# A change to a kernel

A Trainium2 kernel in raw Bass. Each change is traced through the code before it is run; then its result is given, and at the end why.

## The inputs

From the reference program:

~~~python
kernel_name = 'mk_recurrent_d1_jaxref_r4_4041e5'
~~~

The reference program's inputs, by name, type and shape:

~~~text
L0_attn_x: float32 [8, 512, 256]
L0_attn_Wq: float32 [256, 1024]
L0_attn_Wk: float32 [256, 1024]
L0_attn_Wv: float32 [256, 1024]
L0_attn_Wg: float32 [256, 1024]
L0_attn_Wo: float32 [1024, 256]
L0_attn_bw: float32 [256, 16]
L0_attn_bb: float32 [16]
L0_attn_gkw: float32 [256, 16]
L0_attn_gkb: float32 [16]
L0_attn_qcw: float32 [1024, 1, 4]
L0_attn_qcb: float32 [1024]
L0_attn_kcw: float32 [1024, 1, 4]
L0_attn_kcb: float32 [1024]
L0_attn_vcw: float32 [1024, 1, 4]
L0_attn_vcb: float32 [1024]
L0_attn_A_log: float32 [16]
L0_attn_D_param: float32 [16]
L0_attn_dt_bias: float32 [16]
L0_attn_onorm_w: float32 [64]
L0_ffn_wqkv: float32 [2, 256, 1536]
L0_ffn_q_scale: float32 [2, 64]
L0_ffn_k_scale: float32 [2, 64]
L0_ffn_wo: float32 [2, 512, 256]
L0_ffn_ln_g: float32 [2, 256]
L0_ffn_ln_b: float32 [2, 256]
L0_ffn_w1: float32 [2, 256, 1364]
L0_ffn_b1: float32 [2, 1364]
L0_ffn_w2: float32 [2, 682, 256]
L0_ffn_b2: float32 [2, 256]
~~~

## The kernel

This version passes the check below. Parts that the changes do not touch are left out, as marked.

~~~python
import numpy as np
import concourse.bass as bass
from concourse import mybir
from contextlib import ExitStack
F32 = mybir.dt.float32
ALU = mybir.AluOpType
ACT = mybir.ActivationFunctionType
AX = mybir.AxisListType
B, T, D = 8, 512, 256
P = 128
NT = T // P
KC = D // P
LAYERS, FH, DH = 2, 8, 64
# ... lines 14 to 24 left out
def ffn_phase(nc, ctx, io, scratch):
# ... lines 26 to 77 left out
    ps = ctx.enter_context(nc.psum_tensor("f_ps", [P, 8, 512], F32))
# ... lines 79 to 139 left out
    def flat(t):
        return t[(slice(None),) * len(t.shape)]
    @block.sync
    def _(sp):
# ... lines 144 to 146 left out
        for dst, src in loads[::-1]:
            sp.dma_start(flat(dst), src).then_inc(loaded, 16)
# ... lines 149 to 205 left out
    def _(act):
# ... lines 207 to 223 left out
        with act.Fori(0, B) as b:
            for l in range(LAYERS):
# ... lines 226 to 240 left out
                for n, (part, w) in enumerate(TURN):
# ... lines 242 to 249 left out
                    dst = (qT, kT)[part]
                    nc.scalar.activation(dst[:, :, w * P:(w + 1) * P],
# ... lines 252 to 291 left out
    def _(dve):
# ... lines 293 to 302 left out
        for rows, ms in ((slice(0, P), slice(0, HM - 1)), (slice(0, HROWS[HM - 1]), slice(HM - 1, HM))):
# ... lines 304 to 324 left out
        with dve.Fori(0, B) as b:
            for l in range(LAYERS):
# ... lines 327 to 444 left out
                dst = xT[:, :, 1:T + 1] if l < LAYERS - 1 else xo
                for c in range(KC):
# ... lines 447 to 449 left out
                    nc.vector.scalar_tensor_tensor(out=dst[:, c, :], in0=ps[:, 4 + c, :],
# ... lines 451 to 454 left out
    def _(pe):
        pe.wait_ge(loaded, 1 + LOADED)
        mm = nc.tensor.matmul
        def shifted(c, t0, t1):
            return xT[:, c, 1 - c + t0:1 - c + t1]
        for l in range(LAYERS):
            for k in range(2):
                for m in range(HM):
                    r, col = HROWS[m], (l * 2 + k) * HM + m
                    for c in range(KC):
                        last = mm(ps[:r, 7, col:col + 1], w1[:, l, c, k * HID + m * P:k * HID + m * P + r],
# ... lines 466 to 474 left out
        with pe.Fori(0, B) as b:
            for l in range(LAYERS):
# ... lines 477 to 480 left out
                def project_v(w):
# ... lines 482 to 485 left out
                    for c in range(KC):
                        last = mm(ps[:, 6 + w % 2, :], shifted(c, w * P, (w + 1) * P),
                                  wqkv[:, l, c, 2 * INNER:3 * INNER], start=c == 0, stop=c == KC - 1)
                    last.then_inc(v_ps, 1)
                for n in range(2 * NT):
# ... lines 491 to 494 left out
                    for c in range(KC):
                        last = mm(ps[:, n % 4, :], shifted(c, w * P, (w + 1) * P),
# ... lines 497 to 513 left out
                def scores(u):
# ... lines 515 to 522 left out
                    for j in range(2):
                        rows = slice(j * DH, (j + 1) * DH)
                        last = mm(ps[:, 2 * (u % 2) + j, k0:2 * P], qT[rows, a, w * P:(w + 1) * P],
# ... lines 526 to 536 left out
                def weigh_v(u):
# ... lines 538 to 544 left out
                    for j in range(2):
                        h = 2 * a + j
                        for k in range(k0, 2):
                            last = mm(ps[:, 6, h * DH:(h + 1) * DH], pT[:, u % 2, 2 * j + k, :],
# ... lines 549 to 562 left out
                for _ in range(WARM):
                    mm(ps[:, 4, :], ident[:, :], wqkv[:, l, 0, 0:512], start=True, stop=True)
# ... lines 565 to 572 left out
                    if u % PAIRS == 0 and u > 0:
                        transpose_o(u // PAIRS - 1)
                transpose_o(NT - 1)
                pe.wait_ge(oT_rdy, 1 + it * NT + NT)
                pe.wait_ge(sm_rdy, 1 + it * NT * FH + NT * FH)
                for c in range(KC):
                    for a in range(PAIRS):
                        last = mm(ps[:, c, :], wo[:, l, a, c * P:(c + 1) * P], oT[:, a, :], start=a == 0, stop=a == PAIRS - 1)
                    last.then_inc(wo_ps, 1)
                for c in range(KC):
                    pe.wait_ge(x1_rdy, 1 + it * KC + c + 1)
                    last = mm(ps[:, 2, :], mean_w[:, :], shifted(c, 0, T), start=c == 0, stop=c == KC - 1)
                last.then_inc(mean_ps, 1)
                def variance():
                    for c in range(KC):
                        pe.wait_ge(xsq_rdy, 1 + it * KC + c + 1)
                        last = mm(ps[:, 3, :], mean_w[:, :], xsq[:, c, :], start=c == 0, stop=c == KC - 1)
                    last.then_inc(var_ps, 1)
                pe.wait_ge(xc_rdy, 1 + it * KC + KC)
                pe.wait_ge(w1_rdy, 1 + 1 + LAYERS * KC)
                for m in range(HM):
                    r = HROWS[m]
                    if m >= 3:
                        pe.wait_ge(am_rdy, 1 + it * HM + m - 2)
                    for part in range(2):
                        for c in range(KC):
                            last = mm(ps[:r, UP_BANK[m % 3] + part, :],
                                      w1[:, l, c, part * HID + m * P:part * HID + m * P + r], xc[:, c, :],
                                      start=c == 0, stop=c == KC - 1)
                    last.then_inc(up_ps, 1)
                    if m == 0:
                        variance()
                if l == LAYERS - 1:
                    pe.wait_ge(std_rdy, 1 + it + 1)
                    transpose_xn(b + 1)
                pe.wait_ge(am_rdy, 1 + it * HM + 4)
                for c in range(KC):
                    for m in range(HM):
                        r = HROWS[m]
                        if c == 0:
                            pe.wait_ge(hh_rdy, 1 + it * HM + m + 1)
                        last = mm(ps[:, 4 + c, :], w2[:r, l, m, c * P:(c + 1) * P], hh[:r, m, :], start=m == 0, stop=m == HM - 1)
                    last.then_inc(dn_ps, 1)
def ffn_constants():
    i = np.arange(0, DH, 2, dtype=np.float32)
    inv = (1.0 / 10000.0 ** (i / DH)).astype(np.float32)
    t = np.arange(T, dtype=np.float32)
    fr = t[:, None] * inv[None, :]
    fr = np.concatenate([fr, fr], -1)
    base = (i + 0.4 * DH) / (1.4 * DH)
    power = (t - T // 2) / 64.0
    s = base[None, :] ** power[:, None]
    s = np.concatenate([s, s], -1)
    sign = np.where(np.arange(DH) < DH // 2, -1.0, 1.0)
    trig = np.stack([np.cos(fr) * s, np.sin(fr) * s * sign, np.cos(fr) / s, np.sin(fr) / s * sign], 1)
    trig = trig.astype(np.float32).reshape(NT, P, 4, DH).transpose(1, 0, 2, 3)
    ii, jj = np.arange(P)[:, None], np.arange(P)[None, :]
    mask = np.concatenate([np.where(jj < ii, NEG, 0.0), np.where(jj > ii, NEG, 0.0)], 1).astype(np.float32)
    return dict(trig=np.ascontiguousarray(trig), mask=mask, ident=np.eye(P, dtype=np.float32),
                mean_w=np.full((P, P), 1.0 / D, np.float32))
def ffn_layout(i):
    c = ffn_constants()
    g = lambda n: np.asarray(i["L0_ffn_" + n])
    chunks = lambda a: np.ascontiguousarray(a.reshape(LAYERS, -1, P, a.shape[-1]).transpose(2, 0, 1, 3))
    w2 = np.zeros((LAYERS, HM * P, D), np.float32)
    w2[:, :HID] = g("w2")
    b1 = np.zeros((LAYERS, 2, HM * P), np.float32)
    b1[:, :, :HID] = g("b1").reshape(LAYERS, 2, HID)
    vec = np.stack([g("ln_g"), g("ln_b"), g("b2")], 1)
    swap = lambda a: np.concatenate([a[:, DH // 2:], a[:, :DH // 2]], 1)
    sc = np.stack([g("q_scale"), swap(g("q_scale")), g("k_scale"), swap(g("k_scale"))], 1)
    c |= dict(x=np.asarray(i["L0_attn_x"]), wqkv=chunks(g("wqkv")), wo=chunks(g("wo")), w1=chunks(g("w1")),
              w2=chunks(w2), b1=np.ascontiguousarray(b1.reshape(LAYERS, 2, HM, P).transpose(3, 0, 1, 2)),
              vecs=np.ascontiguousarray(vec.reshape(LAYERS, 3, KC, P).transpose(3, 0, 1, 2)),
              scales=np.ascontiguousarray(np.broadcast_to(sc[None], (P, LAYERS, 4, DH))))
    return c
H, TAPS = 16, 4
GH = 4
GW = GH * DH
NG = H // GH
# ... lines 653 to 658 stand in the diff
BL = 16
NBL = P // BL
RMS_EPS = 1e-6
LOG_FLOOR = -200.0
def delta_phase(nc, ctx, io, scratch, out):
    def sb(name, shape):
        return ctx.enter_context(nc.sbuf_tensor("d_" + name, shape, F32))
    sems = []
    def sem(name):
        sems.append(ctx.enter_context(nc.semaphore("d_" + name)))
        return sems[-1]
    wqkv = sb("wqkv", [P, 3, KC, H * DH])
    wg = sb("wg", [P, KC, H * DH])
    wo = sb("wo", [P, H * DH // P, D])
    wgate = sb("wgate", [P, KC, 2 * H])
    cw = sb("cw", [P, 3, H * DH // P, TAPS + 1])
    rows = sb("rows", [P, 5, H])
    onw = sb("onw", [P, DH])
    rope = sb("rope", [P, NT, 2, 2, DH // 2])
    tri = sb("tri", [P, 4, P])
    mshift = sb("mshift", [P, P])
    m16 = sb("m16", [P, 2 * BL])
    ident = sb("ident", [P, P])
    INCL, EXCL, AFTER, ALL = range(4)
    xnT = sb("xnT", [P, KC, T])
    zg = sb("zg", [P, NT, 2 * H])
    eb = sb("eb", [P, NT, H])
    ab = sb("ab", [P, NT, H])
    sp1 = sb("sp1", [P, NT, H])
    expA = sb("expA", [P, H])
    la = sb("la", [P, NT, H])
    coef = sb("coef", [P, 6, NT, H])
    BETA, G_INCL, G_EXCL, G_AFTER, G_ALL, B_AFTER = range(6)
    acc = sb("acc", [P, 2, T])
    xc = sb("xc", [P, 3, CT, T])
    gsb = sb("gsb", [P, 2, NT, GW])
    m1 = sb("m1", [P, 2 * GW])
    m2 = sb("m2", [P, 2 * GW])
    qk = sb("qk", [P, 2, 2, GW])
    ss = sb("ss", [P, 2 * GH])
    rn = sb("rn", [P, 2 * GH])
    qkd = sb("qkd", [P, GH])
    sq = m1
    kbg = sb("kbg", [P, 2, GW])
    qg = sb("qg", [P, GW])
    kqT = sb("kqT", [P, GP, 2, P])
    kbT = sb("kbT", [P, GP, P])
    lm = sb("lm", [P, GH, P])
    ex = sb("ex", [P, GH, P])
    em = sb("em", [P, GH, P])
    LT = sb("LT", [P, NT, GH, P])
    AT = sb("AT", [P, 2, NT, GH, P])
    kgT = sb("kgT", [P, 2, NT, GP, P])
    qgT = sb("qgT", [P, 2, NT, GP, P])
    kl = sb("kl", [P, 2, NT, GW])
    v = sb("v", [P, 2, NT, GW])
    dq = sb("dq", [P, 2, NT, GH])
    gt = sb("gt", [P, 2, NT, GP])
    LB = sb("LB", [P, BL, BL])
    TB = sb("TB", [P, BL, BL])
    pb = sb("pb", [P, BL * BL])
    qkp = pb[:, 0:GW]
    T16 = sb("T16", [P, NQ, 2 * BL])
    R16 = sb("R16", [P, NQ, 2 * BL])
    Y16 = sb("Y16", [P, NQ, 2 * BL])
    T32 = kbg[:, :, :].rearrange("p k (q t) -> p (k q) t", t=32)
    R32, Y32 = R16, Y16
    T64 = sb("T64", [P, NQ, 64])
    Y64 = T64
    Rf = sb("Rf", [P, NQ, P])
    St = sb("St", [P, 2, GP, DH])
    Sg = sb("Sg", [P, GP, DH])
    rh = sb("rh", [P, GP, 2, DH])
    us = sb("us", [P, GH, DH])
    vq = sb("vq", [P, GP, 2, DH])
    ms = sb("ms", [P, NQ])
    ro = sb("ro", [P, NQ])
    on = sb("on", [P, NT, GW])
    oT = sb("oT", [P, H * DH // P, T])
    gate = sb("gate", [P, KC, T])
# ... lines 739 to 741 left out
    ps = ctx.enter_context(nc.psum_tensor("d_ps", [P, 8, 512], F32))
# ... lines 743 to 850 left out
    def flat(t):
        return t[(slice(None),) * len(t.shape)]
# ... lines 853 to 861 left out
    def _(sp):
        for x in sems:
            sp.sem_inc(x, 1)
        def inverse_io(i):
# ... lines 866 to 869 left out
            for r in range(4):
                q = slice(32 * r, 32 * r + 32)
# ... lines 872 to 897 left out
        for dst, src in loads[::-1]:
            sp.dma_start(flat(dst), src).then_inc(loaded, 16)
# ... lines 900 to 930 left out
    def _(pool):
# ... lines 932 to 939 left out
        def decay_rhs(i, s, bt, c):
            n = lambda k=1, m=1: i * NT * m + c * m + k
            hs = slice(s * GH, (s + 1) * GH)
# ... lines 943 to 961 left out
        def prepare_q(i, s, bt, c):
            n = lambda k=1, m=1: i * NT * m + c * m + k
            hs = slice(s * GH, (s + 1) * GH)
# ... lines 965 to 967 left out
        def prepare_k(i, s, bt, c):
            par = s % 2
            hs = slice(s * GH, (s + 1) * GH)
            tt(hd(kl[:, par, c, :]), hd(qk[:, c % 2, 1, :]), heads(coef[:, B_AFTER, c, hs]), ALU.mult).then_inc(kl_rdy, 1)
        def recur(i, s, bt, c):
            n = lambda k=1, m=1: i * NT * m + c * m + k
            par = s % 2
            if 0 < c < NT - 1:
                pool.wait_ge(st_rdy, 1 + val(i, NT - 1, c))
                pool.wait_ge(gt_rdy, 1 + 2 * n())
                tt(Sg[:, :, :], St[:, (c - 1) % 2, :, :], heads(gt[:, par, c, :], GP), ALU.mult).then_inc(sg_rdy, 1)
# ... lines 979 to 981 left out
            tt(vq[:, :, :, :].rearrange("p a j d -> p (a j) d"), hd(v[:, par, c, :]), heads(dq[:, par, c, :]), ALU.mult).then_inc(vq_rdy, 1)
# ... lines 983 to 1022 left out
    def _(act):
# ... lines 1024 to 1058 left out
        def intake(i, s, bt, c):
            n = lambda k=1, m=1: i * NT * m + c * m + k
            par = s % 2
            act.wait_ge(vin_ps, 1 + n())
            A(v[:, par, c, :], ps[:, V_BANK[c], 0:GW], ACT.Copy).then_inc(v_rdy, 1)
# ... lines 1064 to 1066 left out
            for j in range(2):
                r = slice(j * DH, (j + 1) * DH)
                A(gt[r, par, c, :], coef[r, G_ALL, c, s * GH:(s + 1) * GH].rearrange("p (a j) -> p a j", j=2)[:, :, j],
# ... lines 1070 to 1080 left out
        def prepare(i, s, bt, c, now):
            n = lambda k=1, m=1: i * NT * m + c * m + k
            par = s % 2
# ... lines 1084 to 1090 left out
            A(kgT[:, par, c, :, :].rearrange("p a t -> p (a t)"), ps[:, 4, GW:2 * GW], ACT.Copy).then_inc(kgT_rdy, 1)
            act.wait_ge(qg_ps, 1 + n())
            A(qgT[:, par, c, :, :].rearrange("p a t -> p (a t)"), ps[:, 5, 0:GW], ACT.Copy).then_inc(qgT_rdy, 1)
        def recur(i, s, bt, c):
# ... lines 1095 to 1097 left out
            A(flat(us).rearrange("p h d -> p (h d)"), ps[:, 2, 0:GW], ACT.Copy).then_inc(us_rdy, 1)
# ... lines 1099 to 1110 left out
        def merge32(i):
            act.wait_ge(y32_ps, 1 + i + 1)
            for r in range(2):
                q = slice(64 * r + 32, 64 * r + 64)
                A(Y32[q, :, :].rearrange("p q t -> p (q t)"), ps[q, 7, :], ACT.Copy).then_inc(y32_rdy, 1)
        def merge32_end(i):
            act.wait_ge(r32_ps, 1 + i + 1)
            for r in range(2):
                q = slice(64 * r, 64 * r + 32)
# ... lines 1120 to 1193 left out
    def _(dve):
        V = nc.vector
        V.memset(one_t[:, :], 1.0).then_inc(init0, 1)
        dve.wait_ge(loaded, 1 + LOADED)
        dve.wait_ge(init0, 1 + 2)
        def gates(nb):
# ... lines 1200 to 1203 left out
            V.tensor_tensor(z3, ps[:, 3, 0:2 * H * NT].rearrange("p (c h) -> p c h", c=NT),
# ... lines 1205 to 1207 left out
            V.tensor_tensor(zg[:, :, H:], zg[:, :, H:], rows[:, 2:3, :].to_broadcast([P, NT, H]), ALU.add).then_inc(zg_rdy, 1)
            dve.wait_ge(zg_rdy, 1 + 2 * nb + 2)
            dve.wait_ge(eb_rdy, 1 + nb + 1)
            V.tensor_scalar(eb[:, :, :], eb[:, :, :], 1.0, None, ALU.add).then_inc(gstep, 1)
            dve.wait_ge(gstep, 1 + nb * 4 + 1)
            V.reciprocal(coef[:, BETA, :, :], eb[:, :, :]).then_inc(gstep, 1)
            dve.wait_ge(sp_rdy, 1 + nb + 1)
            V.scalar_tensor_tensor(out=sp1[:, :, :], in0=zg[:, :, H:], scalar=0.0, in1=sp1[:, :, :],
                                   op0=ALU.max, op1=ALU.add).then_inc(gstep, 1)
            dve.wait_ge(gstep, 1 + nb * 4 + 3)
            V.scalar_tensor_tensor(out=sp1[:, :, :], in0=sp1[:, :, :], scalar=-1.0,
# ... lines 1219 to 1221 left out
            V.tensor_scalar(la[:, :, :], sp1[:, :, :], LOG_FLOOR, None, ALU.max).then_inc(la_rdy, 1)
            dve.wait_ge(sum_rdy, 1 + nb + 1)
            V.tensor_tensor(coef[:, B_AFTER, :, :], coef[:, BETA, :, :], coef[:, G_AFTER, :, :], ALU.mult).then_inc(coef_rdy, 1)
        def conv_items(i, s, ns):
            for n in ns:
# ... lines 1227 to 1229 left out
                for k in range(1, TAPS):
                    if k > 1:
                        dve.wait_ge(cv_mid, 1 + val(i, 12, 2 * n + k - 1))
                    V.scalar_tensor_tensor(out=a[:, k:], in0=ps[:, CV_BANK[n], 0:T - k],
                                           scalar=cw[:, X, s * CT + t, TAPS - 1 - k:TAPS - k], in1=a[:, k:],
                                           op0=ALU.mult, op1=ALU.add).then_inc(cv_mid if k < TAPS - 1 else cv_acc, 1)
        def intake(i, s, bt, c):
# ... lines 1237 to 1240 left out
            for e, m, name in ((0, m1, rot_rdy), (1, m2, rot_rdy)):
                V.tensor_tensor(m[:, :].rearrange("p (h a i) -> p h a i", h=2 * GH, a=2),
                                src[:, :, e:e + 1, :].to_broadcast([P, 2 * GH, 2, DH // 2]),
                                rope[:, c, e:e + 1, :, :].to_broadcast([P, 2 * GH, 2, DH // 2]), ALU.mult).then_inc(name, 1)
        def norms(i, s, bt, c):
# ... lines 1246 to 1248 left out
            V.tensor_reduce(ss[:, :], hd(sq[:, :], 2 * GH), AX.X, ALU.add).then_inc(ss_mid, 1)
            dve.wait_ge(ss_mid, 1 + n())
            V.tensor_scalar(ss[:, :], ss[:, :], RMS_EPS, None, ALU.add).then_inc(ss_rdy, 1)
        def scale_keys(i, s, bt, c):
# ... lines 1253 to 1255 left out
            for k, name in ((0, BETA), (1, G_INCL)):
                V.tensor_tensor(hd(kbg[:, k, :]), hd(qk[:, c % 2, 1, :]), heads(coef[:, name, c, s * GH:(s + 1) * GH]),
                                ALU.mult).then_inc(kbg_rdy, 1)
        def mask_decay(i, s, bt, c):
# ... lines 1260 to 1262 left out
            V.tensor_tensor(em[:, :, 1:], ex[:, :, 0:P - 1], mshift[:, 1:].rearrange("p (o t) -> p o t", o=1).to_broadcast([P, GH, P - 1]),
                            ALU.mult).then_inc(em_rdy, 1)
        def products(i, s, bt, c):
            n = lambda k=1, m=1: i * NT * m + c * m + k
            par = s % 2
            dve.wait_ge(kk_ps, 1 + n())
            dve.wait_ge(em_rdy, 1 + n())
            for j in range(2):
                bank = ps[:, 6 + j, :].rearrange("p (a k t) -> p a k t", a=GP, k=2)
                pick = lambda t: t.rearrange("p (a j) t -> p a j t", j=2)[:, :, j, :]
                V.tensor_tensor(pick(LT[:, c, :, :]), bank[:, :, 0, :], pick(ex[:, :, :]), ALU.mult).then_inc(lt_rdy, 1)
                V.tensor_tensor(pick(AT[:, par, c, :, :]), bank[:, :, 1, :], pick(em[:, :, :]), ALU.mult).then_inc(at_rdy, 1)
        def dot_qk(i, s, bt, c):
            n = lambda k=1, m=1: i * NT * m + c * m + k
            dve.wait_ge(qkn_rdy, 1 + n())
            V.tensor_tensor(qkp, qk[:, c % 2, 0, :], qk[:, c % 2, 1, :], ALU.mult).then_inc(qkd_mid, 1)
            dve.wait_ge(qkd_mid, 1 + 2 * n(0) + 1)
            V.tensor_reduce(qkd[:, :], hd(qkp), AX.X, ALU.add).then_inc(qkd_mid, 1)
            dve.wait_ge(qkd_mid, 1 + 2 * n())
            V.tensor_tensor(dq[:, s % 2, c, :], qkd[:, :], rows[:, 4, s * GH:(s + 1) * GH], ALU.mult).then_inc(dq_rdy, 1)
        def substitute(i):
            dve.wait_ge(lb_rd, 1 + i * 32 + 32)
            dve.wait_ge(tb_wr, 1 + i * 32)
            for t in range(1, BL):
                k = val(i, 2 * (BL - 1), 2 * t - 1)
                pv = pb[:, 0:t * t].rearrange("p (c j) -> p c j", c=t)
                V.tensor_tensor(pv, LB[:, 0:t, t:t + 1].rearrange("p j o -> p o j").to_broadcast([P, t, t]),
                                TB[:, 0:t, 0:t].rearrange("p j c -> p c j"), ALU.mult).then_inc(tbs, 1)
                dve.wait_ge(tbs, 1 + k)
                last = V.tensor_reduce(TB[:, t, 0:t], pv, AX.X, ALU.add, negate=True).then_inc(tbs, 1)
                dve.wait_ge(tbs, 1 + k + 1)
            V.memset(pb[:, 0:1], 0.0).then_inc(tb_step, 1)
        def merge16(i):
            dve.wait_ge(t16_rd, 1 + i * 64 + 64)
            V.transpose(flat(R16).rearrange("p q t -> p (q t)"), flat(T16).rearrange("p q t -> p (q t)")).then_inc(b16_rdy, 1)
            dve.wait_ge(b16_ps, 1 + 2 * i + 1)
            dve.wait_ge(r32_ps, 1 + i)
            dve.wait_ge(t32_ps, 1 + i)
            V.tensor_tensor(flat(Y16), ps[:, 4, :].rearrange("p (q t) -> p q t", q=NQ),
                            m16[:, :].rearrange("p (o t) -> p o t", o=1).to_broadcast([P, NQ, 32]), ALU.mult).then_inc(b16_rdy, 1)
        def merge16_end(i):
            dve.wait_ge(b16_ps, 1 + 2 * i + 2)
            V.tensor_tensor(flat(kbg).rearrange("p k n -> p (k n)"), flat(T16).rearrange("p q t -> p (q t)"), ps[:, 6, :],
                            ALU.subtract).then_inc(b32_rdy, 1)
            dve.wait_ge(b32_rdy, 1 + 2 * i + 1)
            V.transpose(flat(R32).rearrange("p q t -> p (q t)"), flat(kbg).rearrange("p k n -> p (k n)")).then_inc(b32_rdy, 1)
        def merge32(i):
            dve.wait_ge(b32_rdy, 1 + 2 * i + 2)
            dve.wait_ge(u_ps, 1 + i * NT)
            for r in range(4):
                q = slice(32 * r, 32 * r + 32)
                V.tensor_copy(Rf[q, :, q], R32[q, :, :]).then_inc(rf_a, 1)
            dve.wait_ge(y64_ps, 1 + i)
            for r in range(2):
                q = slice(32 * r, 32 * r + 32)
                V.tensor_copy(T64[q, :, q], T32[q, :, :]).then_inc(t64_rdy, 1)
        def merge32_end(i):
            dve.wait_ge(t32_ps, 1 + i + 1)
            V.tensor_scalar(T64[32:64, :, 0:32], ps[32:64, 0, :].rearrange("p (q t) -> p q t", q=NQ), -1.0, None,
                            ALU.mult).then_inc(t64_rdy, 1)
        def solve_rhs(i, s, bt, c):
            n = lambda k=1, m=1: i * NT * m + c * m + k
            par = s % 2
            if c > 0:
                dve.wait_ge(x_ps, 1 + val(i, NT - 1, c))
                dve.wait_ge(u_ps, 1 + n(0))
                dve.wait_ge(v_rdy, 1 + n())
                for j in range(2):
                    V.tensor_tensor(rh[:, :, j, :], v[:, par, c, :].rearrange("p (a j d) -> p a j d", a=GP, j=2)[:, :, j, :],
                                    ps[:, j, 0:GP * DH].rearrange("p (a d) -> p a d", a=GP), ALU.subtract).then_inc(rh_rdy, 1)
        def state(i, s, bt, c):
            if c < NT - 1:
                dve.wait_ge(s_ps, 1 + val(i, NT - 1, c + 1))
                dst = St[:, c % 2, :, :].rearrange("p a d -> p (a d)")
                src = ps[:, 2, GW:GW + GP * DH]
                if c == 0:
                    V.tensor_copy(dst, src).then_inc(st_rdy, 1)
                else:
                    dve.wait_ge(sg_rdy, 1 + val(i, NT - 2, c))
                    V.tensor_tensor(dst, flat(Sg).rearrange("p a d -> p (a d)"), src, ALU.add).then_inc(st_rdy, 1)
        def outputs(i, s, bt, c):
            n = lambda k=1, m=1: i * NT * m + c * m + k
            dve.wait_ge(o_ps, 1 + n())
            dve.wait_ge(vq_rdy, 1 + n())
            if c == 0:
                dve.wait_ge(oT_ps, 1 + 2 * i)
# ... lines 1349 to 1355 stand in the diff
            dve.wait_ge(ro_rdy, 1 + i)
            V.tensor_reduce(ms[:, :], hd(osq(s), NQ), AX.X, ALU.add).then_inc(ms_mid, 1)
            dve.wait_ge(ms_mid, 1 + i + 1)
            V.tensor_scalar(ms[:, :], ms[:, :], 1.0 / DH, RMS_EPS, ALU.mult, ALU.add).then_inc(ms_rdy, 1)
        def output(b):
            for m in range(KC):
                dve.wait_ge(wo_ps, 1 + b * KC + m + 1)
                if m == 0:
                    dve.wait_ge(gate_in, 1 + b * 16 + 16)
                    dve.wait_ge(zT_ps, 1 + b * 2)
                V.tensor_tensor(z[:, m, :], ps[:, m, :], gate[:, m, :], ALU.mult).then_inc(z_rdy, 1)
            dve.wait_ge(x_in, 1 + b * 16 + 16)
            for k in range(2):
                dve.wait_ge(zT_ps, 1 + b * 2 + k + 1)
                xv = xio[:, 2 * k:2 * k + 2, :].rearrange("p w n -> p (w n)")
                V.tensor_tensor(xv, xv, ps[:, 2 + k, :], ALU.add).then_inc(xo_rdy, 1)
        gates(0)
        conv_items(0, 0, range(6))
        def tiles(i, s, bt, now=None):
            for c in range(NT):
                if now and c > 0:
                    solve_rhs(*now, c - 1)
                scale_keys(i, s, bt, c)
                mask_decay(i, s, bt, c)
                if c + 1 < NT:
                    norms(i, s, bt, c + 1)
                dot_qk(i, s, bt, c)
                if now and c > 0:
                    state(*now, c - 1)
                    outputs(*now, c - 1)
                if c + 2 < NT:
                    intake(i, s, bt, c + 2)
                if now and c == 0:
                    dve.wait_ge(y64_ps, 1 + now[0] + 1)
                products(i, s, bt, c)
        intake(0, 0, 0, 0)
        norms(0, 0, 0, 0)
        intake(0, 0, 0, 1)
        tiles(0, 0, 0)
        conv_items(1, 1, range(0, 2))
        substitute(0)
        conv_items(1, 1, range(2, 4))
        dve.wait_ge(init1, 1 + 5)
        merge16(0)
        intake(1, 1, 0, 0)
        conv_items(1, 1, range(4, 6))
        merge16_end(0)
        merge32(0)
        norms(1, 1, 0, 0)
        merge32_end(0)
        intake(1, 1, 0, 1)
        with dve.Fori(0, B) as b:
            for s in range(NG):
                i = b * NG + s
                tiles(i + 1, (s + 1) % NG, b + (s + 1) // NG, (i, s, b))
                solve_rhs(i, s, b, NT - 1)
                conv_items(i + 2, (s + 2) % NG, range(0, 1))
                outputs(i, s, b, NT - 1)
                substitute(i + 1)
                mean_squares(i, s)
                if s == 2:
                    gates(b + 1)
                conv_items(i + 2, (s + 2) % NG, range(1, 2))
                conv_items(i + 2, (s + 2) % NG, range(2, 4))
                merge16(i + 1)
                intake(i + 2, (s + 2) % NG, b + (s + 2) // NG, 0)
                conv_items(i + 2, (s + 2) % NG, range(4, 6))
                merge16_end(i + 1)
                merge32(i + 1)
                norms(i + 2, (s + 2) % NG, b + (s + 2) // NG, 0)
                intake(i + 2, (s + 2) % NG, b + (s + 2) // NG, 1)
                merge32_end(i + 1)
                if s == NG - 1:
                    output(b)
    @block.tensor
    def _(pe):
        mm, tr = nc.tensor.matmul, nc.tensor.transpose
        def gates(nb):
            pe.wait_ge(xn_in, 1 + nb * 16 + 16)
            if not isinstance(nb, int):
# ... lines 1436 to 1438 left out
            for c in range(NT):
                for k in range(KC):
                    last = mm(ps[:, 3, c * 2 * H:(c + 1) * 2 * H], xnT[:, k, c * P:(c + 1) * P], wgate[:, k, :],
                              start=k == 0, stop=k == KC - 1)
            last.then_inc(zg_ps, 1)
        def gate_sums(nb):
            pe.wait_ge(la_rdy, 1 + nb + 1)
            for k in range(4):
                last = mm(ps[:, 2, k * NT * H:(k + 1) * NT * H], tri[:, k, :], la[:, :, :].rearrange("p c h -> p (c h)"),
                          start=True, stop=True)
            last.then_inc(sum_ps, 1)
        def g_proj(i, s, bt, cs):
            for c in cs:
# ... lines 1452 to 1461 left out
                for k in range(KC):
                    last = mm(ps[:, 2 + c % 2, 0:GW], xnT[:, k, c * P:(c + 1) * P], wg[:, k, s * GW:(s + 1) * GW],
                              start=k == 0, stop=k == KC - 1)
                last.then_inc(g_ps, 1)
        def conv(i, s, bt, ns):
            for n in ns:
# ... lines 1468 to 1478 left out
                for k in range(KC):
                    last = mm(ps[:, CV_BANK[n], :], wqkv[:, X, k, s * GW + t * P:s * GW + (t + 1) * P], xnT[:, k, :],
# ... lines 1481 to 1509 left out
        def decay_sums(i, s, bt, c):
# ... lines 1511 to 1517 left out
            mm(ps[:, 6, :], tri[:, AFTER, :], lm[:, :, :].rearrange("p h t -> p (h t)"), start=True, stop=True).then_inc(e_ps, 1)
        def keys_T(i, s, bt, c):
# ... lines 1520 to 1523 left out
            for t in range(GP):
# ... lines 1525 to 1529 left out
            for k in range(2):
                for t in range(GP):
                    last = tr(ps[:, 4, k * GW + t * P:k * GW + (t + 1) * P], kbg[:, k, t * P:(t + 1) * P], ident[:, :])
            last.then_inc(kb_ps, 1)
        def queries_T(i, s, bt, c):
# ... lines 1535 to 1537 left out
            for t in range(GP):
                last = tr(ps[:, 5, t * P:(t + 1) * P], qg[:, t * P:(t + 1) * P], ident[:, :])
            last.then_inc(qg_ps, 1)
        def products(i, s, bt, c):
            n = lambda k=1, m=1: i * NT * m + c * m + k
            pe.wait_ge(kqT_rdy, 1 + n())
            pe.wait_ge(kbT_rdy, 1 + n())
            pe.wait_ge(ex_rdy, 1 + n())
            for j in range(2):
                r = slice(j * DH, (j + 1) * DH)
                for a in range(GP):
                    last = mm(ps[:, 6 + j, a * 2 * P:(a + 1) * 2 * P], kbT[r, a, :],
                              kqT[r, a, :, :].rearrange("p k t -> p (k t)"), start=True, stop=True)
            last.then_inc(kk_ps, 1)
        LTq = LT[:, :, :, :].rearrange("p c h t -> p (c h) t")
        def merge16(i, s, bt):
            pe.wait_ge(t16_rd, 1 + i * 64 + 64)
            pe.wait_ge(cv_acc, 1 + val(i + 1, 6, 4))
            pe.sem_inc(passed, 1)
            for r in range(4):
                q = slice(32 * r, 32 * r + 32)
                for m in range(NQ):
                    last = mm(ps[q, 4, 32 * m:32 * m + 32], LTq[q, m, q], T16[q, m, :], start=True, stop=True)
            last.then_inc(b16_ps, 1)
            intake(i + 1, s, bt, 0)
            g_proj(i + 1, s, bt, range(2))
            pe.wait_ge(b16_rdy, 1 + 2 * i + 2)
            pe.sem_inc(passed, 1)
            for r in range(4):
                q = slice(32 * r, 32 * r + 32)
                for m in range(NQ):
                    last = mm(ps[q, 6, 32 * m:32 * m + 32], R16[q, m, :], Y16[q, m, :], start=True, stop=True)
            last.then_inc(b16_ps, 1)
            g_proj(i + 1, s, bt, range(2, NT))
        def merge32(i):
            pe.wait_ge(b32_rdy, 1 + 2 * i + 1)
            pe.sem_inc(passed, 1)
            for r in range(2):
                q1, q2 = slice(64 * r, 64 * r + 32), slice(64 * r + 32, 64 * r + 64)
                for m in range(NQ):
                    last = mm(ps[q2, 7, 32 * m:32 * m + 32], LTq[q1, m, q2], T32[q1, m, :], start=True, stop=True)
            last.then_inc(y32_ps, 1)
        def merge32_end(i):
            pe.wait_ge(y32_rdy, 1 + 2 * i + 2)
            pe.wait_ge(b32_rdy, 1 + 2 * i + 2)
            pe.sem_inc(passed, 1)
            for r in range(2):
                q1, q2 = slice(64 * r, 64 * r + 32), slice(64 * r + 32, 64 * r + 64)
                for m in range(NQ):
                    last = mm(ps[q1, 1, 32 * m:32 * m + 32], Y32[q2, m, :], R32[q2, m, :], start=True, stop=True)
            last.then_inc(r32_ps, 1)
            q2 = slice(32, 64)
            pe.wait_ge(v_rdy, 1 + val(i + 1, NT, 1))
            pe.sem_inc(passed, 1)
            for m in range(NQ):
                last = mm(ps[q2, 0, 32 * m:32 * m + 32], R32[q2, m, :], Y32[q2, m, :], start=True, stop=True)
            last.then_inc(t32_ps, 1)
        def merge64(i, s, bt):
            if s == 0:
                pe.wait_ge(z_rdy, 1 + KC * bt)
            pe.wait_ge(t64_rdy, 1 + 3 * i + 3)
            pe.wait_ge(rf_b, 1 + 2 * i + 2)
            pe.sem_inc(passed, 1)
            for m in range(NQ):
                last = mm(ps[64:, m // 8, 64 * (m % 8):64 * (m % 8) + 64], LTq[0:64, m, 64:], T64[0:64, m, :], start=True, stop=True)
            last.then_inc(y64_ps, 1)
        def merge64_end(i):
            pe.wait_ge(y64_rdy, 1 + 2 * i + 2)
            pe.wait_ge(rf_a, 1 + 4 * i + 4)
            pe.sem_inc(passed, 1)
            for m in range(NQ):
                last = mm(ps[0:64, m // 8, 64 * (m % 8):64 * (m % 8) + 64], Y64[64:, m, :], Rf[64:, m, 64:], start=True, stop=True)
            last.then_inc(r64_ps, 1)
        def carried(i, s, bt, c):
            n = lambda k=1, m=1: i * NT * m + c * m + k
            par = s % 2
            if c == 0:
                pe.wait_ge(rf_a, 1 + 4 * i + 4)
                pe.wait_ge(rf_b, 1 + 2 * i + 2)
                pe.wait_ge(rf_c, 1 + 2 * i + 2)
                pe.wait_ge(oT_rdy, 1 + CT * i)
                pe.wait_ge(kl_rdy, 1 + val(i, NT, NT))
                pe.wait_ge(v_rdy, 1 + val(i, NT, NT))
                pe.wait_ge(at_rdy, 1 + val(i, 2 * NT, 2 * NT))
                pe.wait_ge(xo_rdy, 1 + 2 * bt)
                pe.wait_ge(cv_acc, 1 + val(i + 1, 6, 6))
# ... lines 1624 to 1633 stand in the diff
            if c > 0:
                pe.wait_ge(rh_rdy, 1 + val(i, 2 * (NT - 1), 2 * c))
            for h in range(GH):
                rhs = rh[:, h // 2, h % 2, :] if c > 0 else v[:, par, c, h * DH:(h + 1) * DH]
                last = mm(ps[:, 2, h * DH:(h + 1) * DH], Rf[:, c * GH + h, :], rhs, start=True, stop=True)
            last.then_inc(u_ps, 1)
        def recur(i, s, bt, c):
            n = lambda k=1, m=1: i * NT * m + c * m + k
            par = s % 2
            pe.wait_ge(us_rdy, 1 + n())
            if c < NT - 1:
                for h in range(GH):
                    a, j = h // 2, h % 2
                    last = mm(ps[j * DH:(j + 1) * DH, 2, GW + a * DH:GW + (a + 1) * DH], kl[:, par, c, h * DH:(h + 1) * DH],
                              us[:, h, :], start=True, stop=True)
                last.then_inc(s_ps, 1)
# ... lines 1650 to 1660 stand in the diff
            pe.wait_ge(g_rdy, 1 + val(i + 2, NT, NT))
            for k in range(CT):
                for c in range(NT):
                    last = tr(ps[:, 2 + k, c * P:(c + 1) * P], on[:, c, k * P:(k + 1) * P], ident[:, :])
                last.then_inc(oT_ps, 1)
        def output(b, i):
            pe.wait_ge(rf_b, 1 + 2 * (i + 1) + 2)
            pe.wait_ge(t64_rdy, 1 + 3 * (i + 1) + 3)
            pe.wait_ge(oT_rdy, 1 + b * NG * CT + NG * CT)
            for m in range(KC):
                for k in range(H * DH // P):
                    last = mm(ps[:, m, :], wo[:, k, m * P:(m + 1) * P], oT[:, k, :], start=k == 0, stop=k == H * DH // P - 1)
                last.then_inc(wo_ps, 1)
            pe.wait_ge(z_rdy, 1 + b * KC + KC)
            for k in range(2):
                for w in range(2):
                    for m in range(KC):
                        last = tr(ps[:, 2 + k, w * D + m * P:w * D + (m + 1) * P], z[:, m, (2 * k + w) * P:(2 * k + w + 1) * P], ident[:, :])
                last.then_inc(zT_ps, 1)
        pe.wait_ge(loaded, 1 + LOADED)
        gates(0)
        gate_sums(0)
        conv(0, 0, 0, range(6))
        g_proj(0, 0, 0, range(NT))
        def tiles(i, s, bt, now=None):
            for c in range(NT):
                if now and c > 1:
                    carried(*now, c - 1)
                if c > 0:
                    decay_sums(i, s, bt, c)
                if now and c == 0:
                    merge64(*now)
                if now and c == 1:
                    carried(*now, 0)
                if now and c > 0:
                    solve(*now, c - 1)
                keys_T(i, s, bt, c)
                queries_T(i, s, bt, c)
                if c + 2 < NT:
                    intake(i, s, bt, c + 2)
                if now and c > 0:
                    recur(*now, c - 1)
                products(i, s, bt, c)
                if c + 1 < NT:
                    intake_v(i, s, bt, c + 1)
                if now and c == 0:
                    merge64_end(now[0])
        intake(0, 0, 0, 0)
        intake_v(0, 0, 0, 0)
        intake(0, 0, 0, 1)
        decay_sums(0, 0, 0, 0)
        tiles(0, 0, 0)
        conv(1, 1, 0, range(6))
        pe.wait_ge(init1, 1 + 5)
        merge16(0, 1, 0)
        merge32(0)
        intake_v(1, 1, 0, 0)
        intake(1, 1, 0, 1)
        decay_sums(1, 1, 0, 0)
        merge32_end(0)
        with pe.Fori(0, B) as b:
            for s in range(NG):
                i = b * NG + s
                tiles(i + 1, (s + 1) % NG, b + (s + 1) // NG, (i, s, b))
                carried(i, s, b, NT - 1)
                conv(i + 2, (s + 2) % NG, b + (s + 2) // NG, range(0, 1))
                solve(i, s, b, NT - 1)
                conv(i + 2, (s + 2) % NG, b + (s + 2) // NG, range(1, 2))
                recur(i, s, b, NT - 1)
                conv(i + 2, (s + 2) % NG, b + (s + 2) // NG, range(2, 6))
                if s == 2:
                    gates(b + 1)
                    gate_sums(b + 1)
                merge16(i + 1, (s + 2) % NG, b + (s + 2) // NG)
                merge32(i + 1)
                intake_v(i + 2, (s + 2) % NG, b + (s + 2) // NG, 0)
                intake(i + 2, (s + 2) % NG, b + (s + 2) // NG, 1)
                decay_sums(i + 2, (s + 2) % NG, b + (s + 2) // NG, 0)
                merge32_end(i + 1)
                out_heads(i, s)
# ... lines 1741 to 1786 left out
~~~

## The check

Each version is built for the chip and then run in the instruction-level simulator with its race detector on. The run must end, and the outputs must be finite and agree with the reference within bounds. A version can fail by a data race, a semaphore race, a deadlock, NaN or inf, wrong values, a read of memory that it has not written, or a refusal by the build. The simulator fills memory that was never written with NaN and refuses most reads of bytes that still belong to an earlier tile.

## Change 1, to the kernel above

~~~diff
--- before.py
+++ after.py
@@ -653,6 +653,7 @@
 GP = GH // 2
 CT = GW // P
 NQ = NT * GH
+O_COL = GP * DH
 CV_BANK = (4, 5, 6, 7, 0, 1)
 V_BANK = (0, 5, 5, 5)
 IN_BANK = (5, 4, 3, 3)
@@ -1349,7 +1350,7 @@
                 dve.wait_ge(zT_ps, 1 + 2 * bt)
             o4 = on[:, c, :].rearrange("p (a j d) -> p a j d", a=GP, j=2)
             for j in range(2):
-                V.tensor_tensor(o4[:, :, j, :], ps[:, j, 0:GP * DH].rearrange("p (a d) -> p a d", a=GP), vq[:, :, j, :],
+                V.tensor_tensor(o4[:, :, j, :], ps[:, j, O_COL:O_COL + GP * DH].rearrange("p (a d) -> p a d", a=GP), vq[:, :, j, :],
                                 ALU.add).then_inc(os_rdy, 1)
         def mean_squares(i, s):
             dve.wait_ge(osq_rdy, 1 + i + 1)
@@ -1624,10 +1625,16 @@
             pe.wait_ge(os_rdy, 1 + 2 * n(0))
             if c > 0:
                 pe.wait_ge(st_rdy, 1 + val(i, NT - 1, c))
-                for j in range(2):
-                    r = slice(j * DH, (j + 1) * DH)
-                    for a in range(GP):
-                        last = mm(ps[:, j, a * DH:(a + 1) * DH], kgT[r, par, c, a, :], St[r, (c - 1) % 2, a, :], start=True, stop=True)
+                for a in range(GP):
+                    for j in range(2):
+                        r = slice(j * DH, (j + 1) * DH)
+                        mm(ps[:, j, O_COL + a * DH:O_COL + (a + 1) * DH], qgT[r, par, c, a, :], St[r, (c - 1) % 2, a, :],
+                           start=a == 0, stop=False, skip_group_check=True)
+                for a in range(GP):
+                    for j in range(2):
+                        r = slice(j * DH, (j + 1) * DH)
+                        last = mm(ps[:, j, a * DH:(a + 1) * DH], kgT[r, par, c, a, :], St[r, (c - 1) % 2, a, :], start=False,
+                                  stop=True, skip_group_check=True)
                 last.then_inc(x_ps, 1)
         def solve(i, s, bt, c):
             par = s % 2
@@ -1650,11 +1657,8 @@
             pe.wait_ge(v_rdy, 1 + val(i + 1, NT, 1))
             for h in range(GH):
                 a, j = h // 2, h % 2
-                r = slice(j * DH, (j + 1) * DH)
-                dst = ps[:, j, a * DH:(a + 1) * DH]
-                if c > 0:
-                    mm(dst, qgT[r, par, c, a, :], St[r, (c - 1) % 2, a, :], start=True, stop=False)
-                last = mm(dst, AT[:, par, c, h, :], us[:, h, :], start=c == 0, stop=True)
+                last = mm(ps[:, j, O_COL + a * DH:O_COL + (a + 1) * DH], AT[:, par, c, h, :], us[:, h, :], start=c == 0,
+                          stop=True, skip_group_check=True)
             last.then_inc(o_ps, 1)
         def out_heads(i, s):
             pe.wait_ge(og_rdy, 1 + i + 1)
~~~

### Trace

**Step 1. The hunks.**
- Hunk 1 adds `O_COL = GP * DH`. With `GH = 4`, `GP = 2` and `DH = 64` this is 128.
- Hunk 2, DVE `outputs`: the read of banks `j` = 0, 1 moves from columns 0:128 to 128:256. It increments `os_rdy` as before.
- Hunk 3, PE `carried`, `c > 0`: four new matmuls of `qgT` with `St` go into `ps[:, j, 128 + a*64 : 128 + (a+1)*64]` with `start=a == 0`. The four `kgT` matmuls into columns 0:128 are reordered with `a` outer and `j` inner, and get `start=False`. `x_ps` stays on the last one.
- Hunk 4, PE `recur`: the `qgT` matmul is removed. The `AT` matmul targets columns 128:256 with `start=c == 0`, and `o_ps` is unchanged.

**Step 2. Shapes and bounds.** The highest column is 128 + 128 = 256, inside the 512 fp32 columns of a bank. The operands `qgT[r, par, c, a, :]` (64 × 128) and `St[r, (c-1)%2, a, :]` (64 × 64) are those of the removed matmul, both in SBUF, and the output is 128 × 64 in PSUM. No allocation grows.

**Step 3. The written-bits for c > 0.** The Trainium skill, "PSUM — Partial Sum Buffer", states that a starting matmul clears the bits of the whole bank on the quadrants it writes, and that a non-starting matmul overwrites where the bit is clear and adds where it is set. Bank 0 by hand (bank 1 is the same):
- `qgT`, a = 0, start: all bits are cleared, and 128:192 is written and set.
- `qgT`, a = 1, no start: the bits of 192:256 are clear, so it overwrites.
- `kgT`, a = 0 and a = 1, no start: the bits of 0:64 and 64:128 are clear, so both overwrite. `solve_rhs` reads the values it read before.
- `recur`, h = 0 and h = 2, `start=False`: the bits of 128:256 are set, so the `AT` product is added.

Does another starting matmul hit bank 0 or 1 between `carried` and `recur`? In `tiles` the calls between them are `decay_sums` (bank 6 in the printed line), `solve` (bank 2), `keys_T` (bank 4 printed), `queries_T` (bank 5) and `intake`, whose body is left out; `IN_BANK = (5, 4, 3, 3)` names neither bank. In the tail, `carried(i, s, b, 3)` is followed by `conv` with n = 0 and n = 1, which `CV_BANK` maps to banks 4 and 5. The items that use banks 0 and 1 (n = 4, 5) come after `recur`. The bits survive on the printed lines.

**Step 4. The case c = 0.** `carried` issues no matmul. In `recur`, h = 0 starts and writes bank 0 at 128:192, and h = 2 starts and writes 192:256. The second start clears bits, not data, and nothing accumulates before DVE reads. Both column ranges that `outputs` reads are written under the new offset.

**Step 5. PE writes against DVE reads of banks 0 and 1.** `carried` begins with `pe.wait_ge(os_rdy, 1 + 2 * n(0))`. For i = 0 the values are 3 at c = 1, 5 at c = 2 and 7 at c = 3, which is two increments per finished `outputs`, so the previous reads of 128:256 are complete. The reads in `solve_rhs` follow `dve.wait_ge(x_ps, 1 + val(i, NT - 1, c))`, which is met by the last of the eight matmuls. The `AT` writes in `recur` come after `solve` has waited on `rh_rdy` at `val(i, 6, 2c)`, so both `solve_rhs` reads are done. `outputs` waits on `o_ps`. Each pair on these banks has its wait.

**Step 6. The read of `St`.** The new matmuls read `St[r, (c-1)%2]` after `pe.wait_ge(st_rdy, 1 + val(i, NT - 1, c))`, the wait that already guards the `kgT` matmuls on the same bytes. Slot 0 is rewritten by `state` at c = 2 only after `s_ps` for that chunk, which PE raises later than `carried` at c = 1. This closes.

**Step 7. The read of `qgT`, now earlier.** The writer is ACT `prepare`: `A(qgT[:, par, c, :, :]..., ps[:, 5, 0:GW], ACT.Copy).then_inc(qgT_rdy, 1)`. No printed PE line waits on `qgT_rdy`, neither before nor after the change, and the removed block carried no wait. Is the write ordered by another semaphore?
- `carried` at c = 0 waits on `v_rdy` at `val(i, NT, NT)`. The fourth increment comes from ACT `intake` for chunk 3, and PE issues `intake_v(c + 1 = 3)` at c = 2, before `queries_T` of chunk 3. This wait does not cover the copy of chunk 3.
- `carried` at c = 0 also waits on `rf_b` at `1 + 2*i + 2`, and `merge32_end(i)` on PE waits on `y32_rdy` at `1 + 2*i + 2`. ACT raises `y32_rdy` in `merge32(i)` after `y32_ps`, which PE raises in `merge32(i)`, after all of `tiles(i)`.
- Group i is prepared in `tiles(i, ...)` one trip ahead: group 0 before the loop, group 1 in trip i = 0, and group 31 in trip i = 30. Its `qgT` is read in the next trip.

The ACT program order is left out, as are the waits of `queries_T` and `intake_v`, which rewrite bank 5. The printed old `recur` read the same bytes after `us_rdy` (an ACT copy) and `v_rdy` at `val(i + 1, NT, 1)`; the new read follows `y32_rdy`, also raised by an ACT copy issued a phase after PE finished `tiles(i)`. `kgT`, written by the ACT line just above, is read at this same place. Whether an explicit `qgT_rdy` wait stands on PE cannot be seen, so the cover rests on `y32_rdy` and `rf_b`.

The overwrite of `qgT[:, par]` by group i + 2 follows `qg_ps`, which PE raises after these reads. An earlier read only widens that margin.

**Step 8. Row tiles in one bank.** The skill's PSUM page warns that different row tiles may not write the same bank at once. In both new loops j = 0 uses rows 0:64 and bank 0, and j = 1 uses rows 64:128 and bank 1. Alternating `j` alternates banks, so each bank sees one row tile among these eight matmuls. The full 128-row `AT` matmul now lands in these banks several semaphore waits later, after `rh_rdy` and `us_rdy`, where it previously followed the 64-row matmul directly.

**Step 9. Groups and semaphore counts.** The groups at 128:256 stay open across DVE's synchronised read of 0:128, and the `kgT` matmuls have no start. Every changed matmul carries `skip_group_check=True`. The PSUM page allows a synchronised read in the middle of a group. `x_ps`, `o_ps` and `os_rdy` keep their counts and their order, so no new wait cycle arises.

**Step 10. Weighing.** The values follow correctly from the written-bits, and no printed line shows a fault. The riskiest new access is the earlier read of `qgT[r, par, c, a, :]` in `carried`, covered by `pe.wait_ge(y32_rdy, 1 + 2 * i + 2)` and `pe.wait_ge(rf_b, 1 + 2 * i + 2)` a phase after the write. A data race there is the most likely failure, ahead of cleared bits from a left-out matmul. The forecast is a pass.

Verdict before the run: it passes the check (chance of passing: 80 in 100).

### Result

The version passed the check. It also gave the right result on a Trainium2 chip.

## Why change 1 passed

A near version failed with a data race:

~~~text
PsumBankConflict: PSUM bank conflict (core 0): DVE READ(d_ps) and the earlier PE WRITE(d_ps) both use PSUM bank 0, partitions 0-31, and nothing orders them: the earlier instruction is PE instruction #4823 and engine DVE is only synchronized with PE instructions through #4820.
Prior Instruction I-8097 :  PE Matmult out=[dt.float32@d_ps_set+192:[[4096, 128], [1, 64]]] in=[dt.float32@d_St_set+64:[[256, 64], [1, 64]], dt.float32@d_qgT_set+384:[[2048, 64], [1, 128]]] start_tensor_calc=False stop_tensor_calc=False tile_size=(64, 128) tile_position=(0, 0) 
[cut]
~~~

From that version to this one:

~~~diff
--- before.py
+++ after.py
@@ -1626,9 +1626,4 @@
             if c > 0:
                 pe.wait_ge(st_rdy, 1 + val(i, NT - 1, c))
-                for j in range(2):
-                    r = slice(j * DH, (j + 1) * DH)
-                    for a in range(GP):
-                        last = mm(ps[:, j, a * DH:(a + 1) * DH], kgT[r, par, c, a, :], St[r, (c - 1) % 2, a, :], start=True, stop=True)
-                last.then_inc(x_ps, 1)
                 for a in range(GP):
                     for j in range(2):
@@ -1636,4 +1631,10 @@
                         mm(ps[:, j, O_COL + a * DH:O_COL + (a + 1) * DH], qgT[r, par, c, a, :], St[r, (c - 1) % 2, a, :],
                            start=a == 0, stop=False, skip_group_check=True)
+                for a in range(GP):
+                    for j in range(2):
+                        r = slice(j * DH, (j + 1) * DH)
+                        last = mm(ps[:, j, a * DH:(a + 1) * DH], kgT[r, par, c, a, :], St[r, (c - 1) % 2, a, :], start=False,
+                                  stop=True, skip_group_check=True)
+                last.then_inc(x_ps, 1)
         def solve(i, s, bt, c):
             par = s % 2
~~~

The change puts two results into banks 0 and 1: the `kgT` products at columns 0:128, which DVE `solve_rhs` reads after `x_ps`, and the `qgT` products at 128:256. The Trainium skill, "PSUM — Partial Sum Buffer", states that two engines on one bank and quadrant collide even at disjoint columns, so the guard has to go by bank. The passing version issues the four `qgT` matmuls first and puts `last.then_inc(x_ps, 1)` on the last of all eight. The same skill page states that matmuls complete in program order, so that wait covers every PE write.

The near version raised `x_ps` after the `kgT` loop and issued the `qgT` matmuls afterwards. The message names one of them: I-8097 reads `d_St` and `d_qgT` and writes `d_ps` at +192 without a start, which is a = 1, j = 0. It is PE #4823, the third after #4820, where DVE's synchronisation ends. The DVE reader is likely `solve_rhs`. That version on the chip: not run.

The new order forces `start=False` on the `kgT` matmuls. A start there would clear the bits at 128:256, and the `AT` matmul would overwrite instead of add (not run). The single `start=a == 0` leaves 0:128 clear, so `kgT` overwrites.

The trace in hindsight. Step 5 decided it: the `solve_rhs` reads follow `x_ps`, "met by the last of the eight matmuls". Step 3 closed the written-bits. One detail of step 3 is false, though its conclusion stands: no `intake` runs between these two calls for a chunk above 0. `tiles` calls `intake` only in passes c = 0 and 1 (`c + 2 < NT`), while `carried` for chunks 1 and 2 comes in passes 2 and 3, and for chunk 3 in the tail.

The ranking was off: step 10 named the earlier `qgT` read as riskiest, while the near version shows the bank guard of step 5 breaking. Step 7 rested on the left-out ACT program order. Step 3 rested on unprinted lines of `decay_sums`, `keys_T` and `conv`. Step 9 assumed the builder accepts `skip_group_check=True` here. The pass with the race detector on settles these three doubts for the simulator, and the chip run gave the right result.

To carry over. When a change adds matmuls into a PSUM bank that another engine reads at other columns, check that the increment the reader waits on covers the last matmul issued into that bank before the read, as one on that matmul or on a later one does. After reordering such matmuls, recount which one starts, since a start clears the bits of the whole bank on the quadrants it writes.
